# A change to a kernel

A Trainium2 kernel in raw Bass. Each change is traced through the code before it is run; then its result is given, and at the end why.

## The inputs

From the reference program:

~~~python
kernel_name = 'mk_seq_postln_d1_jaxref_r4_720aa2'
~~~

The reference program's inputs, by name, type and shape:

~~~text
L0_attn_x: float32 [8, 512, 256]
L0_attn_Wqkv: float32 [768, 256]
L0_attn_bqkv: float32 [768]
L0_attn_Wout: float32 [256, 256]
L0_attn_bout: float32 [256]
L0_attn_Wimp: float32 [1, 256]
L0_attn_bimp: float32 [1]
L0_attn_Walpha: float32 [16, 256]
L0_attn_balpha: float32 [16]
L0_attn_spike_threshold: float32 []
L0_attn_log_k: float32 [16]
L0_attn_qk_scale: float32 []
L0_ffn_ln1_g: float32 [256]
L0_ffn_ln1_b: float32 [256]
L0_ffn_ln2_g: float32 [256]
L0_ffn_ln2_b: float32 [256]
L0_ffn_Wq: float32 [256, 256]
L0_ffn_Wk: float32 [256, 256]
L0_ffn_Wv: float32 [256, 256]
L0_ffn_Wo: float32 [256, 256]
L0_ffn_Wg: float32 [256, 8]
L0_ffn_W1: float32 [8, 256, 1024]
L0_ffn_b1: float32 [8, 1024]
L0_ffn_W2: float32 [8, 1024, 256]
L0_ffn_b2: float32 [8, 256]
~~~

## The kernel

This version passes the check below. Parts that the changes do not touch are left out, as marked.

~~~python
from contextlib import ExitStack
from math import factorial, log
import concourse.bass as bass
from concourse import mybir
ALU = mybir.AluOpType
ACT = mybir.ActivationFunctionType
AX = mybir.AxisListType
F32 = mybir.dt.float32
F16 = mybir.dt.float16
BF16 = mybir.dt.bfloat16
P = 128
EPS = 1e-5
# ... lines 13 to 20 left out
def build(nc, a, out):
    x_d = a["L0_attn_x"]
    B, T, C = x_d.shape
    H = a["L0_attn_log_k"].shape[0]
    D = C // H
    E, _, F = a["L0_ffn_W1"].shape
    NT = T // P
    N = B * NT
    CH = C // P
    FC = F // P
    HPC = H // CH
    G = 4
    NG = H // G
# ... lines 34 to 38 left out
    OFF = {3: 0, 2: 512, 0: 896, 1: 1024}
    SW = sum(W)
    REGIONS = [[3], [2, 0], [1]]
    assert D == 16 and NT == 4 and T == 512 and H == 16 and C == 256 and SW == 1280
    x_t = x_d.rearrange("b (t p) c -> b p t c", p=P)
    out_t = out.rearrange("b (t p) c -> b p t c", p=P)
    ROWS = 2 * P
# ... lines 46 to 51 stand in the diff
        def sem(name):
            return top.enter_context(nc.semaphore(name))
        def sb(ctx, name, shape, dt=F32):
            return ctx.enter_context(nc.sbuf_tensor(name, shape, dt))
        X = sb(top, "X", [P, N, C])
# ... lines 57 to 62 left out
        with ExitStack() as ctx:
# ... lines 64 to 72 left out
            POS = {0: (0, 0), 1: (512, 0), 3: (896, 384), 2: (1024, 0)}
# ... lines 74 to 118 left out
            planes_d = nc.dram_tensor("planes_a_scratch", [2, 2, 4 * CH, P, T], F16, kind="Internal").ap()
# ... lines 120 to 195 left out
                    def chain(ins):
                        step[0] += 1
                        ins.then_inc(dve_a0, 1)
                        dve.wait_ge(dve_a0, step[0])
# ... lines 200 to 278 left out
            nth = {}
# ... lines 280 to 291 left out
            with nc.Block() as block:
                @block.sync
                def _(sp):
                    for n in range(BEGIN, END):
# ... lines 296 to 315 left out
                        if g is not None:
# ... lines 317 to 322 left out
                            rows = planes_d[b % 2].rearrange("l (o c) (q s r d) t -> l c q s r d o t", c=CH, q=2, s=2, r=2)
                            for s in range(2):
                                for par in range(2):
                                    dst = 64 * par
                                    hi, lo = rows[0, gg // 2, gg % 2, s, par], rows[1, gg // 2, gg % 2, s, par]
                                    sp.dma_start(STG[dst:dst + D, g % STGS, :, s, :], hi).then_inc(staged[g % STGS], 16)
                                    for qk in range(2):
                                        first, second = (hi, lo) if qk == 0 else (lo, hi)
# ... lines 331 to 389 left out
                def _(act):
                    act.preload_act_table_set("natural_log_exp_and_others")
                    for n in range(BEGIN, END):
                        s, t = n // SUB, n % SUB
                        rooted = False
                        if t < 3 and 0 <= s < HEADS:
# ... lines 396 to 398 left out
                            at = OFF[REGIONS[t][0]]
# ... lines 400 to 403 left out
                        if t < 3 and 0 <= h < HEADS:
# ... lines 405 to 407 left out
                            at, w = [(0, 512), (512, 512), (1024, 256)][t]
# ... lines 409 to 411 left out
                        if 0 <= h < HEADS:
# ... lines 413 to 417 left out
                            act.activation(w, w, ACT.Square, bias=gsc[:, b % 2, 1, i, hh:hh + 1],
                                           scale=gsc[:, b % 2, 0, i, hh:hh + 1]).then_inc(hyp_ready, 1)
# ... lines 420 to 454 left out
                def _(pe):
# ... lines 456 to 469 left out
                    for n in range(BEGIN, END):
# ... lines 471 to 480 left out
                        if t < 3 and 0 <= s < HEADS:
# ... lines 482 to 486 left out
                            at = 0
# ... lines 488 to 493 left out
                        if t < 3 and 0 <= h < HEADS:
# ... lines 495 to 499 left out
                            first = True
                            for k in ([0], [1, 3], [2])[t]:
                                at = POS[k][1]
                                for i in range(k, NT):
# ... lines 504 to 506 left out
                                    first = False
                            for k in ([0], [1, 3], [2])[t]:
                                at = POS[k][1]
# ... lines 510 to 513 left out
                        for k in range(NT):
# ... lines 515 to 524 left out
                            for j in range(G):
                                at = POS[k][0]
# ... lines 527 to 580 left out
                def _(dve):
                    step = [0]
                    def chain(ins):
                        step[0] += 1
                        ins.then_inc(dve_a, 1)
                        dve.wait_ge(dve_a, step[0])
# ... lines 587 to 590 left out
                    for n in range(BEGIN, END):
# ... lines 592 to 621 left out
                        if g is not None:
                            dve.wait_ge(yr_full, g + 1)
                            b, at = g // NG, G * (g % NG) * D
# ... lines 625 to 700 left out
                        if b is not None:
# ... lines 702 to 705 left out
                            dve.tensor_tensor(stat[:, :, 4 * H:5 * H], al[:, :, 0:H],
                                              rcurv[:, :].unsqueeze(1).broadcast_to([P, NT, H]), ALU.mult).then_inc(stat_ready, 1)
# ... lines 708 to 725 left out
        with ExitStack() as ctx:
            NP = H // 2
# ... lines 728 to 734 left out
            RT = NT // 2
# ... lines 736 to 747 left out
            NMR = sb(ctx, "NMR", [2 * TP, 2, 2, P], F16)
# ... lines 749 to 751 left out
            rin = sb(ctx, "rinb", [P, NT, G])
# ... lines 753 to 758 stand in the diff
            rn = sb(ctx, "rnb", [P, 2, 2, NT])
            shift_d = nc.dram_tensor("shift_scratch", [2, 2, 2 * TP, P], F16, kind="Internal").ap()
            planes_d = nc.dram_tensor("planes_scratch", [2, 2, 2 * CH, P, T], F16, kind="Internal").ap()
# ... lines 762 to 764 left out
            bank = [mis, ctx.enter_context(nc.psum_tensor("bankb", [P, 512], F32))]
# ... lines 766 to 771 stand in the diff
            xn1 = sem("xn1")
            bank_full = sem("bank_full")
# ... lines 774 to 796 left out
            xn2 = sem("xn2")
            stored_x = sem("stored_x")
            dve_b = sem("dve_b")
            def slot(step, t):
                return TP * step + t
            BEGIN = slot(-15, 0)
            END = slot(NP * (B - 1) + 26, 0)
            def at_batch(n, step, t):
                d = n - slot(step, t)
                b = d // (NP * TP)
                return b if d % (NP * TP) == 0 and 0 <= b < B else None
            def at_group(n, step, t):
# ... lines 809 to 814 stand in the diff
            nth = {}
# ... lines 816 to 821 left out
            with nc.Block() as block:
                @block.sync
                def _(sp):
# ... lines 825 to 827 left out
                    for n, name in enumerate(["ln1_g", "ln1_b", "ln2_g", "ln2_b"]):
                        sp.dma_start(gcol[:, n, :], a["L0_ffn_" + name].rearrange("(k p) -> p k", p=P),
                                     allow_slow_non_contiguous=True).then_inc(b_loaded, 16)
                    sp.dma_start(WO[:, :, :], a["L0_ffn_Wo"].rearrange("(k p) c -> p k c", p=P)).then_inc(b_loaded, 16)
# ... lines 832 to 837 stand in the diff
                            b, p0 = g // NG, 2 * (g % NG)
# ... lines 839 to 853 left out
                        for half in range(2):
                            b = at_batch(n, -5, 2 + 8 * half)
                            if b is not None:
                                if half == 0:
                                    sp.wait_ge(pl_stored, 32 * b + 32)
                                    if b >= 2:
                                        sp.wait_ge(t_full, NP * TP * (b - 1))
# ... lines 861 to 871 left out
                        if b is not None:
                            sp.wait_ge(xn2, NT * (b + 1))
                            sp.dma_start(xm_d[NT * b:NT * (b + 1)].rearrange("n p c -> p n c"), X[:, NT * b:NT * (b + 1), :]).then_inc(stored_m, 16)
                    sp.wait_ge(stored_x, 16 * B)
                @block.gpsimd
                def _(pool):
# ... lines 878 to 880 left out
                        pool.memset(STG[64 * par + 32:64 * par + 64, :, 1, :, :], SHIFT).then_inc(b_set, 1)
# ... lines 882 to 887 stand in the diff
                            if b >= 1:
                                pool.wait_ge(bank_full, nth["h", 1, b - 1] + 1)
                            for i in range(NT):
                                pool.tensor_scalar(XN[:, i, :], X[:, NT * b + i, :], rn[:, 0, 0, i:i + 1], rn[:, 0, 1, i:i + 1],
                                                   ALU.mult, ALU.add).then_inc(xn1, 1)
                        for u in range(2 * CH):
                            b = at_batch(n, -8 + u // 2, 4 + 3 * (u % 2))
                            if b is not None:
                                if u == 0 and b >= 1:
                                    pool.wait_ge(pl_stored, 32 * b)
                                pool.wait_ge(bank_out, nth["q", u, b] + 1)
                                pool.tensor_copy(HI[:, u, :], QF[:, u, :]).then_inc(bhi, 1)
                                pool.wait_ge(bhi, 4 * b + u + 1)
                                pool.tensor_tensor(LO[:, u, :], QF[:, u, :], HI[:, u, :], ALU.subtract).then_inc(blo, 1)
                        for half in range(2):
                            b = at_batch(n, 20, 4 * half)
                            if b is not None:
                                rows = slice(RT * half, RT * (half + 1))
                                xr = X[:, NT * b + RT * half:NT * b + RT * (half + 1), :]
                                pool.wait_ge(bank_out, nth["w", half, b] + 1)
                                pool.tensor_tensor(X2[:, rows, :], X2[:, rows, :], xr, ALU.add).then_inc(x2_ready, 1)
                                pool.wait_ge(x2_ready, 2 * b + half + 1)
                                if half == 0 and b >= 1:
                                    pool.wait_ge(stored_x, 16 * b)
                                pool.tensor_tensor(RS[:, rows, :], X2[:, rows, :], xr, ALU.add).then_inc(rs_ready, 1)
# ... lines 913 to 920 left out
                def _(act):
                    act.wait_ge(b_loaded, 144)
                    act.wait_ge(b_set, 4)
                    for n in range(BEGIN, END):
# ... lines 925 to 932 left out
                        if g is not None:
# ... lines 934 to 936 left out
                            act.activation(yT[:, :], avP[:, :], ACT.Copy).then_inc(yt_out, 1)
# ... lines 938 to 945 left out
                        for kind, i, step, t in USES:
# ... lines 947 to 950 left out
                            act.wait_ge(bank_full, u + 1)
# ... lines 952 to 955 left out
                            elif kind == "q":
                                if b >= 1:
                                    act.wait_ge(blo, 4 * (b - 1) + i + 1)
                                act.activation(QF[:, i, :], src[:, :], ACT.Copy,
                                               scale=float(D) ** -0.5 if i < CH else 1.0).then_inc(bank_out, 1)
# ... lines 961 to 979 left out
                def _(pe):
# ... lines 981 to 986 left out
                    for n in range(BEGIN, END):
# ... lines 988 to 1040 left out
                        for kind, i, step, t in USES:
# ... lines 1042 to 1073 left out
                            else:
                                pe.wait_ge(bank_out, nth["m", 1, b] + 1)
# ... lines 1076 to 1079 left out
                            mm.then_inc(bank_full, 1)
                @block.vector
                def _(dve):
                    steps = [0]
                    def chain(ins):
                        steps[0] += 1
                        ins.then_inc(dve_b, 1)
                        dve.wait_ge(dve_b, steps[0])
# ... lines 1088 to 1095 left out
                    for n in range(BEGIN, END):
# ... lines 1097 to 1106 left out
                        if g is not None:
# ... lines 1108 to 1112 left out
                            dve.tensor_tensor(NMR[:, g % 2, 1, :], nmf[:, :], NMR[:, g % 2, 0, :], ALU.subtract).then_inc(nmr_done, 1)
                        g = at_group(n, 8, 4)
                        if g is not None:
                            dve.wait_ge(yr_full, g + 1)
                            b, at = g // NG, G * (g % NG) * D
                            if g % NG == 0 and b >= 2:
                                dve.wait_ge(bank_full, nth["y", 1, b - 2] + 1)
                            av = avP[:, :].rearrange("p (i j d) -> p i j d", i=NT, j=G)
                            chain(dve.reciprocal(rin[:, :, :], av[:, :, :, D]))
                            dve.tensor_tensor(Y[:, b % 2, :, at:at + G * D].rearrange("p i (j d) -> p i j d", d=D), av[:, :, :, 0:D],
                                              rin[:, :, :].unsqueeze(3).broadcast_to([P, NT, G, D]), ALU.mult).then_inc(by_ready, 1)
# ... lines 1124 to 1143 left out
                        if b is not None:
                            dve.wait_ge(sd2, b + 1)
                            if b >= 1:
# ... lines 1147 to 1178 stand in the diff
            XS = sb(ctx, "XS", [P, 2, 2, C])
            YS = sb(ctx, "YS", [P, 2, 2, C])
            XT = sb(ctx, "XT", [P, CH, ROWS])
            B1T = sb(ctx, "B1T", [P, E * FC])
            B2S = sb(ctx, "B2S", [3, E * C], BF16)
# ... lines 1184 to 1191 stand in the diff
            gate = sb(ctx, "gate", [P, 2, N])
            bst = sb(ctx, "bstc", [P, 4, 6])
            mv = sb(ctx, "mvc", [P, 2, NT, 2])
            sd = sb(ctx, "sdc", [P, 2, 3, NT])
            XH = sb(ctx, "XH", [P, 2, CH, ROWS], F16)
# ... lines 1197 to 1202 stand in the diff
            cmp_e = HT[:, 0, 0:E * KEYS].rearrange("p (e n) -> p e n", e=E)
            pos = HT[:, 1, 384:384 + 3 * COLS].rearrange("p (n c) -> p n c", n=3)
            tab = HT[:, 1, 576:576 + 4 * BLOCKS].rearrange("p (n c) -> p n c", n=4)
# ... lines 1206 to 1216 stand in the diff
            b2_loaded = sem("b2_loaded")
            b2_moved = sem("b2_moved")
            cst = sem("cst")
# ... lines 1220 to 1229 stand in the diff
            x2_loaded = [sem(f"x2_loaded{b}") for b in range(B)]
            y_loaded = [sem(f"y_loaded{b}") for b in range(B)]
# ... lines 1232 to 1247 left out
            scale_ready = sem("scale_ready")
            o_ready = sem("o_ready")
# ... lines 1250 to 1284 stand in the diff
                        sp.wait_ge(ys_stored[s], 32 * ((SLOTS + 1 - s) // 2))
                    for b in range(B):
                        for k, y in enumerate((Y1, Y2)):
                            sp.dma_start(y[:, NT * b:NT * (b + 1), :],
                                         yr_d[N * k + NT * b:N * k + NT * (b + 1)].rearrange("n p c -> p n c")).then_inc(y_loaded[b], 16)
                    for b in range(B):
                        sp.wait_ge(o_ready, NT * (b + 1))
                        sp.dma_start(out_t[b], X[:, NT * b:NT * (b + 1), :]).then_inc(o_stored, 16)
                    sp.wait_ge(o_stored, 16 * B)
                @block.gpsimd
                def _(pool):
# ... lines 1296 to 1315 stand in the diff
                            pool.wait_ge(xt_full, j + 1)
                        for h in range(2):
                            pool.indirect_dma_start(out=XS[:, s, h, :], out_offset=None, in_=xm_d.rearrange("s p c -> (s p) c"),
                                                    in_offset=bass.IndirectOffsetOnAxis(ap=src[:, 2 * j + h:2 * j + h + 1], axis=0)).then_inc(xs_loaded[s], 16)
                    def scatter(j):
                        s = j % 2
                        pool.wait_ge(ys_ready, j + 3)
                        for h in range(2):
                            pool.indirect_dma_start(out=yr_d.rearrange("s p c -> (s p) c"),
                                                    out_offset=bass.IndirectOffsetOnAxis(ap=dst[:, 2 * j + h:2 * j + h + 1], axis=0),
# ... lines 1326 to 1332 stand in the diff
                    for j in range(SLOTS):
                        if j + 3 < SLOTS:
                            gather(j + 3)
                        scatter(j)
                @block.scalar
# ... lines 1338 to 1367 stand in the diff
                        for k in range(CH):
                            ins = act.activation(XT[:, k, :], mis[:, k * ROWS:(k + 1) * ROWS], ACT.Identity,
                                                 scale=gcol[:, 2, k:k + 1], bias=gcol[:, 3, k:k + 1])
# ... lines 1371 to 1383 left out
                    act.wait_ge(expert_ready, 1)
# ... lines 1385 to 1396 left out
                    def normal(b):
                        act.wait_ge(scale_ready, b + 1)
                        for i in range(NT):
                            z = X[:, NT * b + i, :]
                            act.activation(z, z, ACT.Identity, scale=sd[:, b % 2, 1, i:i + 1], bias=sd[:, b % 2, 2, i:i + 1]).then_inc(o_ready, 1)
                    for b in range(B):
                        act.wait_ge(var3, NT * (b + 1))
                        act.activation(sd[:, b % 2, 0, :], mv[:, b % 2, :, 1], ACT.Sqrt, bias=epsc[:, :]).then_inc(sd3, 1)
                        if b >= 1:
                            normal(b - 1)
# ... lines 1407 to 1429 stand in the diff
                        for k in range(CH):
                            for h in range(2):
                                mm = pe.transpose(mis[:, k * ROWS + h * P:k * ROWS + (h + 1) * P], XS[:, s, h, k * P:(k + 1) * P], ident[:, :])
                        mm.then_inc(xt_full, 1)
                    def hidden(s, e, ready, free):
                        pe.wait_ge(xh_ready, ready)
                        for f in range(FC):
# ... lines 1437 to 1440 left out
                            for k in range(CH):
                                hi = W1H[:, bass.ds(e * PER_E + (k * F + f * P), P)]
                                lo = W1L[:, bass.ds(e * PER_E + (k * F + f * P), P)]
# ... lines 1444 to 1448 left out
                    def outputs(s, e, ready, free):
# ... lines 1450 to 1452 left out
                        for k in range(FC):
                            if k % 2 == 0:
                                pe.wait_ge(hl_ready, ready + k // 2)
                            hi = W2H[:, bass.ds(e * PER_E + k * C, C)]
                            lo = W2L[:, bass.ds(e * PER_E + k * C, C)]
                            for w, src in ((hi, HH), (hi, HL), (lo, HH)):
                                for h in range(2):
                                    mm = pe.matmul(yP[s][:, h * C:(h + 1) * C], src[:, s, k, h * P:(h + 1) * P], w,
                                                   start=False, stop=(k == FC - 1 and w is lo and h == 1))
                        mm.then_inc(y_full, 1)
                    def expert_of(j):
                        return pe.value_load(expert[0:1, bass.ds(j, 1)], min_val=0, max_val=E - 1)
# ... lines 1465 to 1470 stand in the diff
                            turn(s, 32 * q + 64, 2 * q + (s + 3))
# ... lines 1472 to 1480 left out
                def _(dve):
                    step = [0]
                    def chain(ins):
                        step[0] += 1
                        ins.then_inc(dve_c, 1)
                        dve.wait_ge(dve_c, step[0])
# ... lines 1487 to 1492 left out
                    def over_e(v):
                        return v.unsqueeze(2).broadcast_to([P, N, E])
                    chain(dve.tensor_reduce(vec[0], LG[:, :, :], AX.X, ALU.max))
                    dve.tensor_tensor(tmp[0], LG[:, :, :], over_e(vec[0]), ALU.subtract).then_inc(lg_off, 1)
# ... lines 1497 to 1500 left out
                    def prefix(src, bufs, n, at):
                        d, turn = 1, 0
                        while d < n:
                            dst = bufs[turn]
                            chain(dve.tensor_copy(at(dst, 0, d), at(src, 0, d)))
                            chain(dve.tensor_tensor(at(dst, d, n), at(src, d, n), at(src, 0, n - d), ALU.add))
                            src, turn, d = dst, 1 - turn, 2 * d
# ... lines 1508 to 1542 stand in the diff
                    chain(dve.tensor_scalar(pos[:, 2, :], pos[:, 0, :], 1.0 / P, -(P - 1) / (2.0 * P), ALU.mult, ALU.add))
# ... lines 1544 to 1553 stand in the diff
                    chain(dve.tensor_reduce(count, cmp_s, AX.X, ALU.add))
                    dve.tensor_scalar(expert[:, :], count, -1.0, None, ALU.add).then_inc(expert_ready, 1)
                    dve.wait_ge(b2_loaded, 16)
                    rest = b2f[:, 1, :]
                    chain(dve.tensor_scalar(b2f[:, 0, :], b2f[:, 0, :], SCALE, None, ALU.mult))
# ... lines 1559 to 1567 left out
                    dve.tensor_copy(B1T[:, :], mis[:, 0:E * FC]).then_inc(b1_ready, 1)
# ... lines 1569 to 1574 left out
                    chain(dve.scalar_tensor_tensor(flat, where, float(P), row, ALU.mult, ALU.add))
                    chain(dve.tensor_tensor(flat, flat, empty, ALU.add))
                    chain(dve.tensor_scalar(flat, flat, -float(P), None, ALU.add))
                    chain(dve.tensor_copy(dst[:, :], flat))
                    chain(dve.tensor_scalar(wrap, flat, float(N * P), -float(N * P), ALU.is_ge, ALU.mult))
# ... lines 1580 to 1589 stand in the diff
                        dve.wait_ge(xt_out, out)
# ... lines 1591 to 1593 left out
                        dve.tensor_tensor(XLO[:, s, :, :], XT[:, :, :], XH[:, s, :, :], ALU.subtract).then_inc(xh_ready, 1)
                    def split_h(s, out, done, order):
                        dve.wait_ge(y_full, done)
                        for b in range(4):
# ... lines 1598 to 1600 left out
                            dve.tensor_tensor(HL[:, s, 2 * b:2 * b + 2, :], H32[:, b, :, :], HH[:, s, 2 * b:2 * b + 2, :],
                                              ALU.subtract).then_inc(hl_ready, 1)
                    def result(s, full, stored):
# ... lines 1604 to 1606 left out
                        dve.tensor_scalar(YS[:, s, :, :].rearrange("p h c -> p (h c)"), yP[s][:, :], 1.0 / SCALE, None, ALU.mult).then_inc(ys_ready, 1)
# ... lines 1608 to 1632 left out
                    for b in range(B):
# ... lines 1634 to 1636 left out
                        for n in tiles:
                            dve.scalar_tensor_tensor(X[:, n, :], Y1[:, n, :], gate[:, 0, n:n + 1], X[:, n, :], ALU.mult, ALU.add).then_inc(z1, 1)
                        if b >= 1:
                            invert(b - 1)
                        for n in tiles:
                            dve.wait_ge(z1, n + 1)
                            dve.scalar_tensor_tensor(X[:, n, :], Y2[:, n, :], gate[:, 1, n:n + 1], X[:, n, :], ALU.mult, ALU.add).then_inc(z2, 1)
                        if b >= 1:
                            offset(b - 1)
                        for n in tiles:
                            dve.wait_ge(z2, n + 1)
                            dve.bn_stats(bst[:, n % NT, :], X[:, n, :]).then_inc(z3, 1)
# ... lines 1649 to 1655 left out
def kernel(**inputs):
# ... lines 1657 to 1667 left out
    shape = inputs["L0_attn_x"].shape
# ... lines 1669 to 1671 left out
~~~

## The check

Each version is built for the chip and then run in the instruction-level simulator with its race detector on. The run must end, and the outputs must be finite and agree with the reference within bounds. A version can fail by a data race, a semaphore race, a deadlock, NaN or inf, wrong values, a read of memory that it has not written, or a refusal by the build. The simulator fills memory that was never written with NaN and refuses most reads of bytes that still belong to an earlier tile.

## Change 1, to the kernel above

~~~diff
--- before.py
+++ after.py
@@ -46,6 +46,11 @@
     SLOTS = N + E - 1
     x2_d = nc.dram_tensor("x2_scratch", [B, P, NT, C], F32, kind="Internal").ap()
     BLOCKS = 2 * SLOTS
+    SCALE = 128.0
+    PER_E = CH * F
+    PIECE = F
+    WPIECES = 2 * E * PER_E // PIECE
+    wp_d = nc.dram_tensor("weight_planes", [4, P, E * PER_E], F16, kind="Internal").ap()
     xm_d = nc.dram_tensor("rows_scratch", [N, P, C], F32, kind="Internal").ap()
     yr_d = nc.dram_tensor("results_scratch", [2 * N + BLOCKS, P, C], F32, kind="Internal").ap()
     with ExitStack() as top:
@@ -753,6 +758,9 @@
             YT = sb(ctx, "YTb", [P, CH, T])
             X2 = sb(ctx, "X2", [P, NT, C])
             RS = sb(ctx, "RS", [P, NT, C])
+            WST = X[:, 0:4, :].rearrange("p n c -> p (n c)")
+            WHI = X[:, 4:6, :].rearrange("p n c -> p (n c)").bitcast(F16)
+            WLO = X[:, 6:8, :].rearrange("p n c -> p (n c)").bitcast(F16)
             bst = sb(ctx, "bstb", [P, 2, NT, 6])
             mv = sb(ctx, "mvb", [P, 2, NT, 2])
             sd = sb(ctx, "sdb", [P, 2, NT])
@@ -766,6 +774,11 @@
             b_loaded = sem("b_loaded")
             b_set = sem("b_set")
             stored_m = sem("stored_m")
+            wst_loaded = sem("wst_loaded")
+            w_grown = sem("w_grown")
+            w_high = sem("w_high")
+            w_low = sem("w_low")
+            w_stored = sem("w_stored")
             var1 = sem("var1")
             sd1 = sem("sd1")
             nr1 = sem("nr1")
@@ -809,6 +822,16 @@
                 d = n - slot(step, t)
                 g = d // (2 * TP)
                 return g if d % (2 * TP) == 0 and 0 <= g < GROUPS else None
+            def at_piece(n, t):
+                d = n - slot(NP + 25, t)
+                return d // 11 if d % 11 == 0 and 0 <= d // 11 < WPIECES else None
+            def piece_of(k):
+                c, half = k // 2, k % 2
+                e, at = c % E, (c % E) * PER_E + half * PIECE
+                if c < E:
+                    return a["L0_ffn_W1"][e].rearrange("(k p) f -> p k f", p=P)[:, half:half + 1, :], 0, at
+                rows = FC // 2
+                return a["L0_ffn_W2"][e].rearrange("(k p) c -> p k c", p=P)[:, rows * half:rows * (half + 1), :], 2, at
             USES = [("h", 0, -11, 0), ("h", 1, -11, 4), ("q", 0, -8, 1), ("q", 1, -8, 5), ("q", 2, -7, 1), ("q", 3, -7, 5),
                     ("v", 0, -2, 0), ("v", 1, -2, 4), ("y", 0, 18, 2), ("y", 1, 18, 6), ("w", 0, 19, 4), ("w", 1, 20, 0),
                     ("m", 0, 23, 0), ("m", 1, 23, 4), ("l", 0, 24, 7)]
@@ -832,6 +855,21 @@
                     sp.dma_start(WG[:, :, :], a["L0_ffn_Wg"].rearrange("(k p) c -> p k c", p=P)).then_inc(b_loaded, 16)
                     sp.wait_ge(b_set, 3)
                     for n in range(BEGIN, END):
+                        k = at_piece(n, 0)
+                        if k is not None:
+                            if k == 0:
+                                sp.wait_ge(stored_m, 32)
+                                sp.wait_ge(bank_full, nth["m", 1, 1] + 1)
+                            else:
+                                sp.wait_ge(w_low, k)
+                            w, plane, at = piece_of(k)
+                            sp.dma_start(WST.rearrange("p (k c) -> p k c", c=w.shape[2]), w).then_inc(wst_loaded, 16)
+                        k = at_piece(n, 10)
+                        if k is not None:
+                            w, plane, at = piece_of(k)
+                            sp.wait_ge(w_low, k + 1)
+                            sp.dma_start(wp_d[plane, :, at:at + PIECE], WHI).then_inc(w_stored, 16)
+                            sp.dma_start(wp_d[plane + 1, :, at:at + PIECE], WLO).then_inc(w_stored, 16)
                         g = at_group(n, 2, 7)
                         if g is not None:
                             sp.wait_ge(nmr_done, g + 1)
@@ -882,6 +920,16 @@
                     pool.wait_ge(b_set, 3)
                     pool.memset(VS[:, :, :, :, :].rearrange("p s i h d -> p (s i h) d")[:, :, D:D + 1], 1.0).then_inc(b_set, 1)
                     for n in range(BEGIN, END):
+                        k = at_piece(n, 3)
+                        if k is not None:
+                            pool.wait_ge(wst_loaded, 16 * (k + 1))
+                            pool.tensor_scalar(WST, WST, SCALE, None, ALU.mult).then_inc(w_grown, 1)
+                            if k >= 1:
+                                pool.wait_ge(w_stored, 32 * k)
+                            pool.wait_ge(w_grown, k + 1)
+                            pool.tensor_copy(WHI, WST).then_inc(w_high, 1)
+                            pool.wait_ge(w_high, k + 1)
+                            pool.tensor_tensor(WLO, WST, WHI, ALU.subtract).then_inc(w_low, 1)
                         b = at_batch(n, -13, 0)
                         if b is not None:
                             pool.wait_ge(nr1, b + 1)
@@ -1147,32 +1195,22 @@
                                 dve.wait_ge(xn2, NT * b)
                             scales(1).then_inc(nr2, 1)
         with ExitStack() as ctx:
-            SCALE = 128.0
             WHOLE = 12582912.0
-            STGW = 4
-            CHUNKS = 2 * E
-            PER_E = CH * F
             COLS = 2 * N
             KEYS = N // 2
-            NUMS = KEYS + SLOTS + P + BLOCKS + 1 + COLS + BLOCKS
+            counts = [KEYS, SLOTS, P, BLOCKS, 1, COLS, BLOCKS, E]
+            NUMS = sum(counts)
             with ExitStack() as early:
                 W1H = sb(early, "W1H", [P, E * PER_E], F16)
                 W1L = sb(early, "W1L", [P, E * PER_E], F16)
             Y1 = sb(ctx, "Y1", [P, N, C])
             Y2 = sb(ctx, "Y2", [P, N, C])
+            W2H = sb(ctx, "W2H", [P, E * PER_E], F16)
+            W2L = sb(ctx, "W2L", [P, E * PER_E], F16)
             with ExitStack() as early:
                 HS = sb(early, "HS", [P, 2, F])
                 HT = sb(early, "HT", [P, 2, F])
                 rowhot = sb(early, "rowhot", [P, COLS, P], BF16)
-                blkhot = sb(early, "blkhot", [P, COLS, BLOCKS], BF16)
-                blkval = sb(early, "blkval", [P, COLS, 2, BLOCKS], BF16)
-                selb = sb(early, "selb", [P, N * E], BF16)
-                b1f = sb(early, "b1f", [E * FC, P])
-                intsc = sb(early, "intsc", [P, NUMS], mybir.dt.int32)
-            W2H = sb(ctx, "W2H", [P, E * PER_E], F16)
-            W2L = sb(ctx, "W2L", [P, E * PER_E], F16)
-            with ExitStack() as early:
-                STW = sb(early, "STW", [P, STGW, PER_E])
             H32 = sb(ctx, "H32", [P, 4, 2, ROWS])
             HH = sb(ctx, "HH", [P, 2, FC, ROWS], F16)
             HL = sb(ctx, "HL", [P, 2, FC, ROWS], F16)
@@ -1184,8 +1222,8 @@
             tri = sb(ctx, "tri", [P, P], BF16)
             ones = sb(ctx, "ones", [P, P], BF16)
             nums = sb(ctx, "nums", [P, NUMS])
-            at = [0, KEYS, KEYS + SLOTS, KEYS + SLOTS + P, KEYS + SLOTS + P + BLOCKS, KEYS + SLOTS + P + BLOCKS + 1, NUMS - BLOCKS, NUMS]
-            keys, tilen, rown, blkn, part, coln, spare = [nums[:, at[n]:at[n + 1]] for n in range(7)]
+            at = [sum(counts[:n]) for n in range(9)]
+            keys, tilen, rown, blkn, part, coln, spare, rise = [nums[:, at[n]:at[n + 1]] for n in range(8)]
             src = sb(ctx, "src", [P, BLOCKS], mybir.dt.uint32)
             dst = sb(ctx, "dst", [P, BLOCKS], mybir.dt.uint32)
             expert = sb(ctx, "expert", [P, SLOTS], mybir.dt.int32)
@@ -1197,6 +1235,12 @@
             XLO = sb(ctx, "XLO", [P, 2, CH, ROWS], F16)
             b2f = sb(ctx, "b2f", [P, 2, 16])
             bp = sb(ctx, "bp", [P, 3, 16], BF16)
+            spare_x = X[:, :, :].rearrange("p n c -> p (n c)").bitcast(BF16)
+            blkhot = spare_x[:, 0:COLS * BLOCKS].rearrange("p (c j) -> p c j", c=COLS)
+            blkval = spare_x[:, COLS * BLOCKS:3 * COLS * BLOCKS].rearrange("p (c v j) -> p c v j", c=COLS, v=2)
+            selb = spare_x[:, 3 * COLS * BLOCKS:3 * COLS * BLOCKS + N * E]
+            b1f = HT[0:E * FC, 1, 896:1024]
+            intsc = rowhot[:, :, :].rearrange("p c r -> p (c r)").bitcast(mybir.dt.int32)[:, 0:NUMS]
             hP = [ctx.enter_context(nc.psum_tensor(f"hP{i}", [P, 512], F32)) for i in range(4)]
             yP = [ctx.enter_context(nc.psum_tensor(f"yP{i}", [P, 512], F32)) for i in range(2)]
             tmp = [HS[:, n // 4, (n % 4) * 256:(n % 4) * 256 + N * E].rearrange("p (n e) -> p n e", e=E) for n in range(8)]
@@ -1206,11 +1250,8 @@
             cmp_s = HT[:, 1, 0:SLOTS * E].rearrange("p (s e) -> p s e", e=E)
             vec = [HT[:, 0, 512 + N * n:512 + N * n + N] for n in range(6)]
             ev = [HT[:, 0, 768 + E * n:768 + E * n + E] for n in range(6)]
-            w_loaded = [sem(f"w_loaded{i}") for i in range(STGW)]
-            w_hi = sem("w_hi")
-            w_grown = sem("w_grown")
-            w_lo1 = sem("w_lo1")
-            w_lo2 = sem("w_lo2")
+            w1_loaded = sem("w1_loaded")
+            w2_loaded = sem("w2_loaded")
             b1_loaded = sem("b1_loaded")
             b1_turned = sem("b1_turned")
             b1_ready = sem("b1_ready")
@@ -1220,10 +1261,13 @@
             lg_off = sem("lg_off")
             lg_exp = sem("lg_exp")
             sel_ready = sem("sel_ready")
+            total_full = sem("total_full")
             rank_full = sem("rank_full")
             parts_ready = sem("parts_ready")
-            hot_ready = sem("hot_ready")
-            val_ready = sem("val_ready")
+            blk_ready = sem("blk_ready")
+            row_ready = sem("row_ready")
+            part_ready = sem("part_ready")
+            col_ready = sem("col_ready")
             tab_full = sem("tab_full")
             expert_ready = sem("expert_ready")
             idx_ready = sem("idx_ready")
@@ -1250,35 +1294,21 @@
             o_stored = sem("o_stored")
             dve_c = sem("dve_c")
             LOOPS = (SLOTS - 3) // 2
-            AHEAD = 6
             assert SLOTS == 2 * LOOPS + 3
-            def planes(c):
-                hi, lo = (W1H, W1L) if c < E else (W2H, W2L)
-                e = c % E
-                return hi[:, e * PER_E:(e + 1) * PER_E], lo[:, e * PER_E:(e + 1) * PER_E]
             with nc.Block() as block:
                 @block.sync
                 def _(sp):
                     sp.dma_start(b1f[:, :], a["L0_ffn_b1"].rearrange("e (k p) -> (e k) p", p=P)).then_inc(b1_loaded, 16)
                     sp.dma_start(b2f[:, 0, :], a["L0_ffn_b2"].rearrange("e f -> (e f)").rearrange("(p j) -> p j", p=P)).then_inc(b2_loaded, 16)
-                    def load_w(c):
-                        if c >= STGW:
-                            k = c - STGW
-                            sp.wait_ge(w_lo1 if k < AHEAD else w_lo2, k + 1 if k < AHEAD else k - AHEAD + 1)
-                        e = c % E
-                        if c < E:
-                            w = a["L0_ffn_W1"][e].rearrange("(k p) f -> p k f", p=P)
-                            to = STW[:, c % STGW, :].rearrange("p (k f) -> p k f", f=F)
-                        else:
-                            w = a["L0_ffn_W2"][e].rearrange("(k p) c -> p k c", p=P)
-                            to = STW[:, c % STGW, :].rearrange("p (k c) -> p k c", c=C)
-                        sp.dma_start(to, w).then_inc(w_loaded[c % STGW], 16)
-                    for c in range(CHUNKS):
-                        load_w(c)
+                    sp.wait_ge(w_stored, 32 * WPIECES)
+                    for n, (w, loaded) in enumerate([(W1H, w1_loaded), (W1L, w1_loaded), (W2H, w2_loaded), (W2L, w2_loaded)]):
+                        for part_of in range(4):
+                            at0 = part_of * 2 * PER_E
+                            sp.dma_start(w[:, at0:at0 + 2 * PER_E], wp_d[n, :, at0:at0 + 2 * PER_E]).then_inc(loaded, 16)
                     sp.wait_ge(parts_ready, 3)
                     for r in range(3):
                         sp.dma_start(B2S[r:r + 1, :], bp[:, r, :]).then_inc(b2_moved, 16)
-                    sp.wait_ge(stored_m, 16 * B)
+                    sp.wait_ge(idx_ready, 1)
                     for b in range(B):
                         sp.dma_start(X[:, NT * b:NT * (b + 1), :], x2_d[b]).then_inc(x2_loaded[b], 16)
                     for s in range(2):
@@ -1296,20 +1326,12 @@
                     pool.memset(tri[:, :], 1.0).then_inc(cst, 1)
                     pool.memset(ones[:, :], 1.0).then_inc(cst, 1)
                     for n, (pattern, base, step) in enumerate([([[ROWS, KEYS]], 0, 0), ([[1, SLOTS]], 0, 0), ([[1, P]], 0, 0), ([[1, BLOCKS]], 0, 0),
-                                                               ([[1, 1]], 0, 1), ([[1, COLS]], 1, 0), ([[P, BLOCKS]], COLS * P + P, 1)]):
+                                                               ([[1, 1]], 0, 1), ([[1, COLS]], 1, 0), ([[P, BLOCKS]], COLS * P + P, 1), ([[-1, E]], E, 0)]):
                         pool.iota(intsc[:, at[n]:at[n + 1]], pattern=pattern, base=base, channel_multiplier=step).then_inc(cst, 1)
-                    pool.wait_ge(cst, 9)
+                    pool.wait_ge(cst, 10)
                     pool.affine_select(out=tri[:, :], in_=tri[:, :], compare_op=ALU.is_gt, fill=0.0,
                                        base=0, pattern=[[1, P]], channel_multiplier=-1).then_inc(cst, 1)
-                    pool.tensor_copy(nums[:, :], intsc[:, :]).then_inc(cst, 1)
-                    for c in range(AHEAD):
-                        hi, lo = planes(c)
-                        pool.wait_ge(w_hi, c + 1)
-                        pool.tensor_tensor(lo, STW[:, c % STGW, :], hi, ALU.subtract).then_inc(w_lo1, 1)
-                    pool.wait_ge(hot_ready, 1)
-                    pool.wait_ge(cst, 11)
-                    pool.tensor_tensor(blkval[:, :, 1, :], blkhot[:, :, :], coln.unsqueeze(2).broadcast_to([P, COLS, BLOCKS]),
-                                       ALU.mult).then_inc(val_ready, 1)
+                    pool.tensor_copy(nums[:, :], intsc).then_inc(cst, 1)
                     def gather(j):
                         s = j % 2
                         if j >= 2:
@@ -1326,7 +1348,6 @@
                                                     in_=YS[:, s, h, :], in_offset=None).then_inc(ys_stored[s], 16)
                     pool.wait_ge(idx_ready, 1)
                     pool.wait_ge(stored_m, 16 * B)
-                    pool.wait_ge(w_lo2, CHUNKS - AHEAD)
                     gather(0)
                     gather(1)
                     gather(2)
@@ -1338,30 +1359,11 @@
                 def _(act):
                     act.wait_ge(lg_off, 1)
                     act.activation(tmp[1], tmp[0], ACT.Exp).then_inc(lg_exp, 1)
-                    def grow(c):
-                        act.wait_ge(w_loaded[c % STGW], 16 * (c // STGW + 1))
-                        act.activation(STW[:, c % STGW, :], STW[:, c % STGW, :], ACT.Copy, scale=SCALE).then_inc(w_grown, 1)
-                    def high(c):
-                        if c < AHEAD:
-                            if c + 1 < AHEAD:
-                                grow(c + 1)
-                            act.wait_ge(w_grown, c + 1)
-                            act.activation(planes(c)[0], STW[:, c % STGW, :], ACT.Copy).then_inc(w_hi, 1)
-                        else:
-                            act.wait_ge(w_loaded[c % STGW], 16 * (c // STGW + 1))
-                            act.activation(planes(c)[0], STW[:, c % STGW, :], ACT.Copy, scale=SCALE).then_inc(w_hi, 1)
-                    grow(0)
-                    for c in range(AHEAD):
-                        high(c)
-                    act.wait_ge(hot_ready, 1)
-                    act.wait_ge(cst, 11)
-                    act.activation(blkval[:, :, 0, :], blkhot[:, :, :], ACT.Copy, scale=part).then_inc(val_ready, 1)
-                    for c in range(AHEAD, E):
-                        high(c)
-                    act.wait_ge(expert_ready, 1)
-                    act.wait_ge(idx_ready, 1)
-                    for c in range(E, CHUNKS):
-                        high(c)
+                    act.wait_ge(cst, 12)
+                    for k in range(2):
+                        half = slice(N * k, N * (k + 1))
+                        act.wait_ge(blk_ready, k + 1)
+                        act.activation(blkval[:, half, 0, :], blkhot[:, half, :], ACT.Copy, scale=part).then_inc(part_ready, 1)
                     def turned(s, full, free):
                         act.wait_ge(xt_full, full)
                         act.wait_ge(xh_ready, free)
@@ -1407,23 +1409,27 @@
                     normal(B - 1)
                 @block.tensor
                 def _(pe):
-                    pe.wait_ge(cst, 11)
+                    pe.wait_ge(cst, 12)
                     pe.wait_ge(b1_loaded, 16)
                     pe.transpose(mis[:, 0:E * FC], b1f[:, :], ident[0:E * FC, 0:E * FC]).then_inc(b1_turned, 1)
                     pe.wait_ge(sel_ready, 1)
-                    pe.matmul(hP[0][:, 0:N * E], tri[:, :], selb[:, :], start=True, stop=True)
-                    pe.matmul(hP[1][:, 0:N * E], ones[:, :], selb[:, :], start=True, stop=True).then_inc(rank_full, 1)
-                    pe.wait_ge(hot_ready, 2)
-                    pe.wait_ge(val_ready, 2)
-                    for c in range(COLS):
-                        mm = pe.matmul(hP[2][:, 0:2 * BLOCKS], rowhot[:, c, :], blkval[:, c, :, :].rearrange("p v j -> p (v j)"),
-                                       start=(c == 0), stop=(c == COLS - 1))
+                    pe.matmul(hP[1][:, 0:N * E], ones[:, :], selb, start=True, stop=True).then_inc(total_full, 1)
+                    pe.matmul(hP[0][:, 0:N * E], tri[:, :], selb, start=True, stop=False)
+                    for d in range(1, N):
+                        mm = pe.matmul(hP[0][:, d * E:N * E], ones[:, :], selb[:, 0:(N - d) * E], start=False, stop=(d == N - 1))
+                    mm.then_inc(rank_full, 1)
+                    for k in range(2):
+                        pe.wait_ge(part_ready, k + 1)
+                        pe.wait_ge(row_ready, k + 1)
+                        pe.wait_ge(col_ready, k + 1)
+                        for c in range(N * k, N * (k + 1)):
+                            mm = pe.matmul(hP[2][:, 0:2 * BLOCKS], rowhot[:, c, :], blkval[:, c, :, :].rearrange("p v j -> p (v j)"),
+                                           start=(c == 0), stop=(c == COLS - 1))
                     mm.then_inc(tab_full, 1)
                     pe.wait_ge(expert_ready, 1)
                     pe.wait_ge(b2_moved, 48)
                     pe.wait_ge(b1_ready, 1)
-                    pe.wait_ge(w_lo1, AHEAD)
-                    pe.wait_ge(w_lo2, CHUNKS - AHEAD)
+                    pe.wait_ge(w1_loaded, 16 * 8)
                     def turn(s, loads, free):
                         pe.wait_ge(xs_loaded[s], loads)
                         pe.wait_ge(xh_ready, free)
@@ -1465,6 +1471,7 @@
                     turn(0, 32, 1)
                     turn(1, 32, 2)
                     hidden(0, expert_of(0), 2, None)
+                    pe.wait_ge(w2_loaded, 16 * 8)
                     with pe.Fori(0, LOOPS) as q:
                         for s in range(2):
                             hidden(1 - s, expert_of(2 * q + (s + 1)), 2 * q + (s + 3), 8 * q + (4 * s + 1))
@@ -1508,35 +1515,32 @@
                         return src
                     probs, top_p = tmp[2], [vec[3], vec[4]]
                     first = [tmp[5], tmp[6]]
+                    dve.wait_ge(cst, 12)
                     for k in range(2):
                         chain(dve.tensor_reduce(top_p[k], probs, AX.X, ALU.max))
                         chain(dve.tensor_tensor(tmp[0], probs, over_e(top_p[k]), ALU.is_equal))
-                        count = prefix(tmp[0], [tmp[3], tmp[4]], E, lambda v, lo, hi: v[:, :, lo:hi])
-                        chain(dve.scalar_tensor_tensor(first[k], count, 1.0, tmp[0], ALU.is_equal, ALU.mult))
+                        chain(dve.tensor_tensor(tmp[3], tmp[0], rise.unsqueeze(1).broadcast_to([P, N, E]), ALU.mult))
+                        chain(dve.tensor_reduce(vec[5], tmp[3], AX.X, ALU.max))
+                        chain(dve.tensor_tensor(first[k], tmp[3], over_e(vec[5]), ALU.is_equal))
                         if k == 0:
                             chain(dve.scalar_tensor_tensor(tmp[1], first[0], -2.0, probs, ALU.mult, ALU.add))
                             probs = tmp[1]
-                    chain(dve.tensor_tensor(selb[:, :].rearrange("p (n e) -> p n e", e=E), first[0], first[1], ALU.add))
+                    chain(dve.tensor_tensor(selb.rearrange("p (n e) -> p n e", e=E), first[0], first[1], ALU.add))
                     dve.sem_inc(sel_ready, 1)
                     chain(dve.tensor_tensor(vec[0], vec[3], vec[4], ALU.add))
                     chain(dve.reciprocal(vec[1], vec[0]))
                     for k in range(2):
                         chain(dve.tensor_tensor(gate[:, k, :], top_p[k], vec[1], ALU.mult))
-                    dve.wait_ge(rank_full, 1)
-                    dve.wait_ge(cst, 11)
-                    tot = tmp[0]
-                    chain(dve.tensor_copy(tot, hP[1][:, 0:N * E].rearrange("p (n e) -> p n e", e=E)))
-                    inc = prefix(tot, [tmp[1], tmp[2]], N, lambda v, lo, hi: v[:, lo:hi, :])
-                    chain(dve.tensor_copy(ev[0], inc[:, N - 1, :]))
+                    dve.wait_ge(total_full, 1)
+                    chain(dve.tensor_reduce(ev[0], hP[1][:, 0:N * E].rearrange("p (n e) -> p e n", e=E), AX.X, ALU.add))
                     chain(dve.tensor_tensor(cmp_e, ev[0].unsqueeze(2).broadcast_to([P, E, KEYS]),
                                             keys.unsqueeze(1).broadcast_to([P, E, KEYS]), ALU.is_gt))
                     chain(dve.tensor_reduce(ev[1], cmp_e, AX.X, ALU.add))
                     tinc = prefix(ev[1], [ev[2], ev[3]], E, lambda v, lo, hi: v[:, lo:hi])
                     chain(dve.tensor_tensor(ev[4], tinc, ev[1], ALU.subtract))
-                    chain(dve.tensor_tensor(tmp[3], inc, tot, ALU.subtract))
-                    chain(dve.tensor_tensor(tmp[4], hP[0][:, 0:N * E].rearrange("p (n e) -> p n e", e=E), tmp[3], ALU.add))
-                    chain(dve.scalar_tensor_tensor(tmp[7], ev[4].unsqueeze(1).broadcast_to([P, N, E]), float(ROWS), tmp[4],
-                                                   ALU.mult, ALU.add))
+                    dve.wait_ge(rank_full, 1)
+                    chain(dve.scalar_tensor_tensor(tmp[7], ev[4].unsqueeze(1).broadcast_to([P, N, E]), float(ROWS),
+                                                   hP[0][:, 0:N * E].rearrange("p (n e) -> p n e", e=E), ALU.mult, ALU.add))
                     for k in range(2):
                         chain(dve.tensor_tensor(tmp[3], first[k], tmp[7], ALU.mult))
                         chain(dve.tensor_reduce(pos[:, 0, N * k:N * (k + 1)], tmp[3], AX.X, ALU.add))
@@ -1544,10 +1548,17 @@
                     chain(dve.tensor_scalar(pos[:, 2, :], pos[:, 2, :], WHOLE, None, ALU.add))
                     chain(dve.tensor_scalar(pos[:, 1, :], pos[:, 2, :], -WHOLE, None, ALU.add))
                     chain(dve.scalar_tensor_tensor(pos[:, 2, :], pos[:, 1, :], -float(P), pos[:, 0, :], ALU.mult, ALU.add))
-                    dve.tensor_tensor(blkhot[:, :, :], blkn.unsqueeze(1).broadcast_to([P, COLS, BLOCKS]),
-                                      pos[:, 1, :].unsqueeze(2).broadcast_to([P, COLS, BLOCKS]), ALU.is_equal).then_inc(hot_ready, 1)
-                    dve.tensor_tensor(rowhot[:, :, :], rown.unsqueeze(1).broadcast_to([P, COLS, P]),
-                                      pos[:, 2, :].unsqueeze(2).broadcast_to([P, COLS, P]), ALU.is_equal).then_inc(hot_ready, 1)
+                    dve.wait_ge(stored_m, 16 * B)
+                    def hot(out, numbers, width, at0, half):
+                        return dve.tensor_tensor(out, numbers.unsqueeze(1).broadcast_to([P, N, width]),
+                                                 pos[:, at0, half].unsqueeze(2).broadcast_to([P, N, width]), ALU.is_equal)
+                    for k in range(2):
+                        half = slice(N * k, N * (k + 1))
+                        hot(blkhot[:, half, :], blkn, BLOCKS, 1, half).then_inc(blk_ready, 1)
+                        hot(rowhot[:, half, :], rown, P, 2, half).then_inc(row_ready, 1)
+                        dve.wait_ge(blk_ready, k + 1)
+                        dve.tensor_tensor(blkval[:, half, 1, :], blkhot[:, half, :], coln[:, half].unsqueeze(2).broadcast_to([P, N, BLOCKS]),
+                                          ALU.mult).then_inc(col_ready, 1)
                     chain(dve.tensor_tensor(cmp_s, tilen.unsqueeze(2).broadcast_to([P, SLOTS, E]),
                                             ev[4].unsqueeze(1).broadcast_to([P, SLOTS, E]), ALU.is_ge))
                     count = HT[:, 1, E * SLOTS:E * SLOTS + SLOTS]
@@ -1580,10 +1591,6 @@
                     chain(dve.tensor_tensor(wrap, wrap, flat, ALU.add))
                     chain(dve.tensor_scalar(wrap, wrap, float(N * P - 1), None, ALU.min))
                     dve.tensor_copy(src[:, :], wrap).then_inc(idx_ready, 1)
-                    for c in range(AHEAD, CHUNKS):
-                        hi, lo = planes(c)
-                        dve.wait_ge(w_hi, c + 1)
-                        dve.scalar_tensor_tensor(lo, STW[:, c % STGW, :], SCALE, hi, ALU.mult, ALU.subtract).then_inc(w_lo2, 1)
                     mid = sem("dve_mid")
                     dve.sem_inc(mid, 1)
                     def split_x(s, out, done, order):
~~~

### Trace

1. The diff, hunk by hunk.
 - Top: `SCALE`, `PER_E`, `PIECE`, `WPIECES` and DRAM `wp_d`.
 - Second phase: `WST`, `WHI`, `WLO` as views of `X[:, 0:8, :]`; five semaphores; `at_piece`, `piece_of`.
 - Second phase, sync: piece loads and two stores per piece. Pool: scale, high plane, low plane.
 - Third phase: `STW` goes, `W2H`/`W2L` move before `HS`; `blkhot`, `blkval`, `selb` become views of `X`, `b1f` of `HT`, `intsc` of `rowhot`; `rise` joins `nums`.
 - Third phase, sync: planes are read from `wp_d`, and the `X` reload waits for `idx_ready` instead of `stored_m`.
 - Pool, ACT, PE and DVE: weight splitting leaves, ranks accumulate in `hP[0]`, and hot tables are built in halves.

2. Sizes. `pos` ends at 384 + 3*COLS and `tab` begins at 576, which suggests COLS = 64 and N = 32, so B = 8. `tmp` slots of 256 = N*E with E = 8 agree. F = 1024, `PER_E` = 2048, `PIECE` = 1024, `WPIECES` = 32, SLOTS = 39, LOOPS = 18, BLOCKS = 78. `X` is 32 KiB per partition, and `Y1` plus `Y2` are 64 KiB, exactly the space of `W1H` plus `W1L`. `HS`, `HT`, `rowhot` take 8 + 8 + 16 KiB, exactly under `H32`, `HH`, `HL`, `XS`, `YS` (8+8+8+4+4).

3. Do all 32 pieces fit before `END`? `END` is slot(8*7 + 26) = slot(82) and the first piece is at slot(33, 0). The definition of `TP` is left out; 8 (two heads by four tiles) fits `NMR` with 16 rows. Then 49 steps give 392 slots; piece 31 loads at offset 341 and stores at 351. They fit.

4. Piece handshakes. Piece 0: sync waits `stored_m` 32 and the `m` bank of batch 1, which covers `X[:, 0:8]`. The batch 2 store comes eight steps after batch 1, so 32 is taken to mean batches 0 and 1; its slot is in a left-out line. Pool waits `wst_loaded` 16, grows to `w_grown` 1, copies, then subtracts to `w_low` 1. Sync stores at t = 10 after `w_low` 1, and `w_stored` reaches 32. Piece 1: the load waits `w_low` 1, and pool waits `w_stored` 32 before overwriting `WHI`. Piece 31: the load waits `w_low` 31, pool waits `w_stored` 992, and the last two stores raise it to 1024. Each wait looks to an earlier slot, so these lines close no cycle.

5. Shapes. W1 half: [128, 1, 1024] at e*2048 + half*1024. W2 half: [128, 4, 256], the same 1024 elements. `WHI` is 512 words viewed as 1024 F16. Pool touches SBUF only. These agree.

6. Constants. Eight iotas replace seven, so the pool wait moves from 9 to 10 and the final count from 11 to 12; PE, ACT and DVE wait 12. `NUMS` = 16+39+128+78+1+64+78+8 = 412 int32, inside `rowhot`. `rowhot` is written after DVE's wait for `cst` 12, which follows the copy out of `intsc`. `b1f` starts at 896; `tab` ends at 576 + 312 = 888. No overlap.

7. Ranks. `hP[0]` opens with `start=True` over all 256 columns, then d = 1 adds `selb[:, 0:248]` into columns 8:256, and d = 31 adds 8 columns with `stop`. All bits are set by the first matmul, so later ones add, as the Trainium skill on PSUM states. `hP[1]` is a separate tensor. `rise` is 8..1, so the maximum picks the first equal expert. The values hold.

8. Who still reads `X` when the new views are written? `selb` begins at BF16 element 3*64*78 = 14976, byte 29952, ending at 30464. At 1024 bytes per tile that is tile 29, in batch 7. The second phase stores that batch by `sp.dma_start(xm_d[...], X[:, NT * b:NT * (b + 1), :]).then_inc(stored_m, 16)`. Is that DMA finished before `chain(dve.tensor_tensor(selb.rearrange(...), first[0], first[1], ALU.add))`? DVE's printed waits before it are its own chain and `cst` 12. `dve.wait_ge(stored_m, 16 * B)` stands later, before `hot`. The second phase's sync ends on `stored_x`, a count of other DMAs. No printed line orders the batch 7 read with the `selb` write. Left-out DVE lines 1487 to 1492 might hold a wait, but none is shown.

9. Do the tables have the same trouble with the weight stores? `blkhot` spans bytes 0 to 9984, tiles 0 to 9, and so covers `WHI` and `WLO` (bytes 4096 to 8192). The first half writes bytes 0 to 4992, into `WHI`; the second covers the rest. The last stores, piece 31, read `WHI` and `WLO` and raise `w_stored` to 1024. Pool's last wait is 992. Only sync waits 1024, in the third phase, and the signals from its plane loads go to PE. DVE waits `stored_m` 128, which counts other DMAs. The Trainium skill on DMA says data descriptors may finish out of order and completion is not FIFO per issuing engine. It also says a strongly ordered increment lands after earlier writes on its engine, but a small-k transfer does not cover all engines, and only the full semaphore count is offered as the ordering. So this pair has no direct wait either, though a detector that credits a queue with order could link it to batch 7's later store. The `selb` pair gets no such help, since its own store is what is unwaited.

10. The remaining changes. The `X` reload waits `idx_ready`, which follows `tab_full`, so PE has finished with `blkval` and `selb`. W2 loads no longer lie over `HS`. `XS` lies over the last part of `rowhot`, and gathers wait `idx_ready`. PE waits `w1_loaded` 128 (eight DMAs of 16) and later `w2_loaded` 128. The halves wait `part_ready`, `row_ready` and `col_ready` in turn. These close.

11. Weighing. Counts, values and table handshakes hold. The riskiest access is `selb` into tile 29 while batch 7's store may still read it, its wait coming only later; `blkhot` over the last `WHI`/`WLO` store is second. Both concern missing order rather than likely timing, so a race report is the forecast. The doubt is a left-out wait, or an ordering of DMAs at the block's end.

Verdict before the run: it fails with a data race (chance of passing: 27 in 100).

### Result

The version failed with a data race.

~~~text
RaceCondition: Single-core race (core 0)
WRITE(X) without proper synchronization with prior op READ(X) that updates stored_m to 128, but this WRITE only waited on stored_m >= 112. The prior op is SDMA packets on HWDGE queue of SP (qSPDynamicHW) engines 0,1,2,3,4,5,6,7,8,9,10,11,12,13,14,15 (#1116 on engine 0).
Prior Instruction I-15577 :  SP DMACopy wait:S[xn2]>=32 out=[dt.float32@rows_scratch_set+917504:[[256, 128], [32768, 4], [1, 256]]] in=[dt.float32@X_set+7168:[[8192, 128], [256, 4], [1, 256]]] queue=qSPDynamicHW mode=Copy oob_is_err=True cce_op=AluOpType.bypass single_packet=False ant_dge_precooked=True  update:S[stored_m]+=16
Current Instruction I-26009 : DVE TensorTensor wait:S[dve_c]>=15 out=[dt.bfloat16@X_set+14976:[[16384, 128], [1, 256]]] in=[dt.float32@HS_set+1280:[[2048, 128], [1, 256]], dt.float32@HS_set+1536:[[2048, 128], [1, 256]]] op=AluOpType.add  update:S[dve_c]++1
~~~

## Trying a fix

Step 8 found it: I-15577 is batch 7's `xm_d` store, reading `X` from float 7168 and raising `stored_m` to 128; I-26009 writes `selb` at BF16 element 14976, covered only to 112. The wait must precede `selb`; step 9's `blkhot` pair needs `w_stored`.

~~~diff
--- before.py
+++ after.py
@@ -1526,4 +1526,5 @@
                             chain(dve.scalar_tensor_tensor(tmp[1], first[0], -2.0, probs, ALU.mult, ALU.add))
                             probs = tmp[1]
+                    dve.wait_ge(stored_m, 16 * B)
                     chain(dve.tensor_tensor(selb.rearrange("p (n e) -> p n e", e=E), first[0], first[1], ALU.add))
                     dve.sem_inc(sel_ready, 1)
@@ -1549,5 +1550,5 @@
                     chain(dve.tensor_scalar(pos[:, 1, :], pos[:, 2, :], -WHOLE, None, ALU.add))
                     chain(dve.scalar_tensor_tensor(pos[:, 2, :], pos[:, 1, :], -float(P), pos[:, 0, :], ALU.mult, ALU.add))
-                    dve.wait_ge(stored_m, 16 * B)
+                    dve.wait_ge(w_stored, 32 * WPIECES)
                     def hot(out, numbers, width, at0, half):
                         return dve.tensor_tensor(out, numbers.unsqueeze(1).broadcast_to([P, N, width]),
~~~

DVE now takes `stored_m` 128 before its first write into `X`, and `w_stored` 1024 before `blkhot` covers `WHI` and `WLO`. Both totals come from DMAs issued in the second phase, which wait for nothing in the third, so no cycle arises and no space changes. The risk is a later fault in the new aliases or the rank accumulation, which the run had not reached; the printed handshakes there appear sound. Chance of passing: 80 in 100.

The patched version passed the check.

The pass confirms that the two waits together clear the report; it was not run on a chip. The patch cures the fault and adds order. The try's "needs `w_stored`" is not proven: `stored_m` 128 likely covers the pair already, subject to left-out slots. Given up is overlap: `selb` and the `sel_ready` signal wait for batch 7's store.

## Why change 1 failed

The rule comes from the message and from the Trainium skill's DMA page: a DMA's own semaphore shows that its data has landed only at the full count, so a write over the bytes that the DMA reads must be ordered after that count, or after something else that itself comes after the read. Before the change `selb` had a buffer of its own, and sync waited for `stored_m` before it reloaded `X`. A chip has no other printed order, so late reads could send `selb` bits into the token rows in `xm_d`.

The trace in hindsight. The forecast was right, by the reported pair. Step 8 decided it, and it holds: tile 29, batch 7's store, and the wait standing after the `selb` write. A slip in step 10: by step 2's sizes `XS` lies over the third quarter of `rowhot`, and `YS` over the last.

Step 9's doubt concerned the last piece's `WHI` and `WLO` stores against `blkhot`. Its "small-k transfer" case likely does not arise. These stores span 128 partitions, and the message lists engines 0 to 15 for batch 7's store. Within one ring a later packet's write comes after an earlier packet's read, so `stored_m` 128 would show those reads finished. That holds if batch 7's store is issued after them, which rests on `TP` being 8 and on its slot in a left-out line. The patched version waits for `w_stored` 1024 as well, so its pass does not settle that doubt.

Step 3's `TP` and step 4's batch 2 slot rested on left-out lines; the pass is consistent with both in the simulator.

To carry over. When a change turns a scratch buffer into a view of a tensor that an earlier DMA may still read, compute the view's byte range and check that its first write is ordered after every DMA read of those bytes, for the small views as well as the largest tables.
